# A change to a kernel

A Trainium2 kernel in raw Bass. Each change is traced through the code before it is run; then its result is given, and at the end why.

## The inputs

From the reference program:

~~~python
kernel_name = 'mk_decoder_postln_d1_seqx_r8_016e7c'
~~~

The reference program's inputs, by name, type and shape:

~~~text
x: float32 [16, 128, 256]
ctx_2048: float32 [16, 128, 256]
L0_attn_Wq: float32 [2048, 256]
L0_attn_Wk: float32 [2048, 256]
L0_attn_Wv: float32 [2048, 256]
L0_attn_Wa: float32 [2048, 256]
L0_attn_ba: float32 [2048]
L0_attn_Wb: float32 [16, 256]
L0_attn_bb: float32 [16]
L0_attn_Wg: float32 [2048, 256]
L0_attn_Wo: float32 [256, 2048]
L0_attn_qc_w: float32 [2048, 1, 4]
L0_attn_qc_b: float32 [2048]
L0_attn_kc_w: float32 [2048, 1, 4]
L0_attn_kc_b: float32 [2048]
L0_attn_vc_w: float32 [2048, 1, 4]
L0_attn_vc_b: float32 [2048]
L0_attn_ln_g: float32 [128]
L0_attn_ln_b: float32 [128]
L0_xattn_ssm_kernel: float32 [16, 256]
L0_xattn_D: float32 [16]
L0_ffn_gate_weight: float32 [64, 256]
L0_ffn_Wg: float32 [64, 176, 256]
L0_ffn_Wu: float32 [64, 176, 256]
L0_ffn_Wd: float32 [64, 256, 176]
L0_ffn_Sg: float32 [352, 256]
L0_ffn_Su: float32 [352, 256]
L0_ffn_Sd: float32 [256, 352]
~~~

## The kernel

This version passes the check below. Parts that the changes do not touch are left out, as marked.

~~~python
from contextlib import ExitStack
import concourse.bass as bass
import numpy as np
from concourse import mybir
FP32 = mybir.dt.float32
BF16 = mybir.dt.bfloat16
INT32 = mybir.dt.int32
UINT32 = mybir.dt.uint32
ALU = mybir.AluOpType
ACT = mybir.ActivationFunctionType
AXIS_X = mybir.AxisListType.X
P = 128
B, T, D = 16, 128, 256
H, DH = 16, 128
# ... lines 15 to 18 left out
DMA = 16
C = 16
NCHUNK = T // C
HK, HD2 = 16, 8
E, M, TOPK, GROUPS, TOPG, CAP = 64, 176, 6, 8, 3, 96
MS = 352
SLOTS = E * CAP
class Pool:
    def __init__(self, nc, ctx):
        self.nc, self.ctx, self.sems = nc, ctx, []
    def sb(self, name, shape, dt=FP32):
        return self.ctx.enter_context(self.nc.sbuf_tensor(name, shape, dt))
    def ps(self, name, shape):
        return self.ctx.enter_context(self.nc.psum_tensor(name, shape, FP32))
    def sem(self, name):
        self.sems.append(self.ctx.enter_context(self.nc.semaphore(name)))
        return self.sems[-1]
def clear(nc, sems):
    numbers = sorted(s.num for s in sems)
    assert numbers == list(range(numbers[0], numbers[-1] + 1))
    with nc.Block() as block:
        @block.sync
        def _(sp):
            sp.sem_clear(range(numbers[0], numbers[-1] + 1))
def projections(nc, xT, w_heads, waT, ba, wbT, bb_col, bb_row, a_dram, bv_dram, gram_dram, beta_dram):
    QB = 4
    NQ = B // QB
    KINDS = 3
    UNITS = NQ * KINDS
    K_SCALE, Q_SCALE = 1.0 / DH, float(DH) ** -0.5
    SET = 4
    SETS = H // SET
    with ExitStack() as ctx:
# ... lines 52 to 64 left out
        ident = m.sb("p1_ident", [P, P])
# ... lines 66 to 71 left out
        gram = [m.sb(f"p1_gram{i}", [P, QB, NCHUNK, 2, C]) for i in range(2)]
        bv = [m.sb(f"p1_bv{i}", [P, QB, P]) for i in range(2)]
        dec = [m.sb(f"p1_dec{i}", [P, SET, P]) for i in range(2)]
# ... lines 75 to 98 left out
        gram_out, bv_out, a_out = ([m.sem(f"p1_{n}_out{i}") for i in range(2)] for n in ("gram", "bv", "a"))
# ... lines 100 to 107 left out
        def _(sp):
# ... lines 109 to 112 left out
            sp.dma_start(ba_sb[:], ba.broadcast_to([3, H * P])).then_inc(consts, DMA)
# ... lines 114 to 117 left out
            with sp.Fori(0, SETS) as hs:
                for j in range(SET):
                    h = hs * SET + j
                    for n in range(NQ):
# ... lines 122 to 125 left out
                        sp.dma_start(a_dram[j * NQ + n, bass.ds(hs * SET, SET), :, :].rearrange("h t i -> t h i"),
                                     dec[i][:]).then_inc(a_out[i], DMA)
                        sp.wait_ge(bv_cp, at)
                        sp.dma_start(bv_dram[b0:b0 + QB, bass.ds(h, 1), :, :].rearrange("b h t i -> t (b h) i"),
                                     bv[i][:]).then_inc(bv_out[i], DMA)
                        sp.wait_ge(gram_k_cp, at)
                        sp.wait_ge(gram_q_cp, at)
                        sp.dma_start(gram_dram[b0:b0 + QB, bass.ds(h, 1), :, :].rearrange("b h t i -> t (b h) i"),
                                     gram[i][:].rearrange("p b c s e -> p b (c s e)")).then_inc(gram_out[i], DMA)
# ... lines 135 to 142 left out
        def _(pool):
            nc.gpsimd.memset(ones[:], 1.0).then_inc(made, 1)
            nc.gpsimd.memset(ones3[:], 1.0).then_inc(made, 1)
            nc.gpsimd.memset(ident[:], 0.0).then_inc(made, 1)
# ... lines 147 to 151 left out
            with pool.Fori(0, SETS) as hs:
                for j in range(SET):
# ... lines 154 to 163 left out
                    pool.wait_ge(proj_done, hs * (SET * UNITS) + (j + 1) * UNITS)
                    pool.wait_ge(conv_done, hs * (SET * UNITS) + (j + 1) * UNITS)
# ... lines 166 to 170 left out
        def _(pe):
# ... lines 172 to 185 left out
            def project(hs, j, n):
                for kind in range(KINDS):
                    u = n * KINDS + kind
                    if not first_units(hs, j, u):
                        pe.wait_ge(conv_done, hs * (SET * UNITS) + j * UNITS + u - 3)
# ... lines 191 to 203 left out
            def grams(hs, j, n):
                at = hs * (SET * NQ) + j * NQ + n
                pe.wait_ge(silu_done, hs * (SET * UNITS) + j * UNITS + (n + 1) * KINDS)
# ... lines 207 to 234 left out
        def _(act):
# ... lines 236 to 251 left out
            def sigmoid(hs, j, u):
# ... lines 253 to 256 left out
                else:
                    act.wait_ge(silu_done, hs * (SET * UNITS))
                nc.scalar.activation(sig[u % 2][:], y[u % 4][:], ACT.Sigmoid).then_inc(sig_done, 1)
            def copies(hs, j, n):
# ... lines 261 to 264 left out
                nc.scalar.activation(dec[i][:], ps_a[:], ACT.Sigmoid).then_inc(a_cp, 1)
# ... lines 266 to 288 left out
        def _(dve):
# ... lines 290 to 329 left out
            def head(hs, j):
                for n in range(NQ):
# ... lines 332 to 339 left out
                    for b in range(QB):
                        last = nc.vector.tensor_scalar(
                            bv[n % 2][:, b, :], ps_v[:, b, :],
                            beta_t[:, n * QB + b, bass.ds(hs * SET + j, 1)], None, ALU.mult)
                    last.then_inc(bv_cp, 1)
            for kind in range(KINDS):
                conv(0, 0, kind)
            with dve.Fori(0, SETS - 1) as hs:
                for j in range(SET):
                    head(hs, j)
            for j in range(SET):
# ... lines 351 to 363 stand in the diff
    PIECE = 2 * C
# ... lines 365 to 371 stand in the diff
        zo = [m.sb(f"p2_zo{g}", [P, 2, C, DH]) for g in range(GR)]
        dec = [m.sb(f"p2_dec{half}", [P, HALF, DH]) for half in range(2)]
        gd = [m.sb(f"p2_gd{g}", [P, C, 2 * C]) for g in range(GR)]
        beta = [m.sb(f"p2_beta{g}", [P, C]) for g in range(GR)]
        w = [m.sb(f"p2_w{g}", [P, C + 1, DH]) for g in range(GR)]
# ... lines 377 to 390 stand in the diff
        FILLS = len(Z_FILLS) + len(O_FILLS)
        O_BANK = 1
        DUNITS = HALF * 2
        zo_zero = m.sem("p2_zo_zero")
        cleared = m.sem("p2_cleared")
        lo_in = m.sem("p2_lo_in")
# ... lines 397 to 401 left out
        leaf_done = m.sem("p2_leaf_done")
        diag_z_made = m.sem("p2_diag_z_made")
        diag_o_made = m.sem("p2_diag_o_made")
        diag_z_used = m.sem("p2_diag_z_used")
        diag_o_used = m.sem("p2_diag_o_used")
        x_done = m.sem("p2_x_done")
        x_z_read = m.sem("p2_x_z_read")
# ... lines 409 to 414 stand in the diff
        mm_done = m.sem("p2_mm_done")
# ... lines 416 to 432 stand in the diff
        STEPS = ((HALF - 1) + (TRI - HALF) + HALF + TRI + 2 * HALF
                 + 2 + HALF * (2 * HALF - RZ - RO) + len(Z_FILLS)
                 + (HALF - 1) + (TRI - HALF) + HALF + TRI + 3 * HALF - 1 + 1)
        def pieces(c):
            return [(r, min(PIECE, c * C - r)) for r in range(0, c * C, PIECE)]
        def carried(c):
            return sum(len(pieces(before)) for before in range(c))
        def seq_rows(dram, g, t0, n):
            return dram[g * BG:(g + 1) * BG, :, bass.ds(t0, n), :].rearrange("b h t i -> (b h) t i")
        def following(c, g):
            return (c, g + 1) if g + 1 < GR else (c + 1, 0)
        @block.vector
        def _(dve):
            for g in range(GR):
                nc.vector.memset(zo[g][:], 0.0).then_inc(zo_zero, 1)
            def leaf(c, g):
# ... lines 449 to 462 left out
                                                               op0=ALU.mult, op1=ALU.add))
                def take_u(s):
                    return done(nc.vector.scalar_tensor_tensor(
                        out=w[g][:, 1 + s, :], in0=zo[g][:, 0, s, :], scalar=beta[g][:, s:s + 1],
                        in1=w[g][:, 1 + s, :], op0=ALU.mult, op1=ALU.subtract, reverse1=True))
# ... lines 468 to 475 stand in the diff
                        after(w_at)
                        dve.sem_inc(half_done, 1)
                        if at:
                            outputs(at - 1)
                    for r in range(-1, s):
                        if 0 < s < HALF:
                            after(max(z_at, w_at))
                            if r < 0:
                                z_at = mul(zo[g][:, 0, s, :], zo[g][:, 0, s, :], w[g][:, 0, :])
                            else:
                                z_at = add_scaled(zo[g][:, 0, s, :], w[g][:, 1 + r, :], gd[g][:, r, s:s + 1])
                        if s > 0:
                            after(max(o_at, w_at, u_at))
                            if r < 0:
                                o_at = mul(zo[g][:, 1, s - 1, :], zo[g][:, 1, s - 1, :], w[g][:, 0, :])
                            else:
                                o_at = add_scaled(zo[g][:, 1, s - 1, :], w[g][:, 1 + r, :], gd[g][:, r, C + s - 1:C + s])
                    if s < HALF:
                        after(z_at)
                        u_at = take_u(s)
                        after(max(z_at, o_at, u_at if s == HALF - 1 else 0))
                        if s == 0:
                            w_at = done(nc.vector.tensor_copy(w[g][:, 0, :], dec[0][:, 0, :]))
                        else:
                            w_at = mul(w[g][:, 0:1 + s, :], w[g][:, 0:1 + s, :],
                                       dec[0][:, s:s + 1, :].broadcast_to([P, 1 + s, DH]))
                for f in range(2):
                    h_at = mul(zo[g][:, f, HALF:, :], zo[g][:, f, HALF:, :], w[g][:, 0:1, :].broadcast_to([P, HALF, DH]))
                dve.wait_ge(hi_in, c * (GR * DMA) + (g + 1) * DMA)
                for f, rows in ((0, range(RZ, HALF)), (1, range(RO, HALF))):
                    for r in rows:
                        after(h_at)
                        for k in range(HALF):
                            h_at = add_scaled(zo[g][:, f, HALF + k, :], w[g][:, 1 + r, :],
# ... lines 510 to 515 stand in the diff
                    if fill < len(Z_FILLS) and Z_FILLS[fill][0] == k:
                        k0, k1 = Z_FILLS[fill]
                        fill += 1
                        dve.wait_ge(x_done, c * (GR * FILLS) + g * FILLS + fill)
                        after(h_at)
                        z_at = count[0] + 1
                        count[0] += 1
                        nc.vector.tensor_tensor(out=zo[g][:, 0, HALF + k0:HALF + k1, :],
                                                in0=zo[g][:, 0, HALF + k0:HALF + k1, :],
                                                in1=ps_x[:, (fill - 1) % 4, 0:k1 - k0, :], op=ALU.add).then_inc(step_done, 1)
                        after(z_at)
                        dve.sem_inc(x_z_read, 1)
                    for r in range(-1, k):
                        if 0 < k < HALF:
# ... lines 530 to 534 left out
                        if k > 0:
# ... lines 536 to 538 left out
                            else:
                                o_at = add_scaled(zo[g][:, 1, s - 1, :], w[g][:, 1 + HALF + r, :],
                                                  gd[g][:, HALF + r, C + s - 1:C + s])
                    if k < HALF:
                        after(z_at)
                        u_at = take_u(s)
                        if k == 0:
                            p_at = done(nc.vector.tensor_copy(pp[:, 0, :], dec[1][:, 0, :]))
                        else:
                            p_at = mul(pp[:, k, :], pp[:, k - 1, :], dec[1][:, k, :])
                            after(max(z_at, o_at))
                            w_at = mul(w[g][:, 1 + HALF:1 + s, :], w[g][:, 1 + HALF:1 + s, :],
                                       dec[1][:, k:k + 1, :].broadcast_to([P, k, DH]))
                mul(zo[g][:, 0, 0:1 + HALF, :], w[g][:, 0:1 + HALF, :], pp[:, HALF - 1:HALF, :].broadcast_to([P, 1 + HALF, DH]))
# ... lines 553 to 564 stand in the diff
                dve.wait_ge(x_done, (at + 1) * FILLS)
                nc.vector.tensor_tensor(out=pp[:].rearrange("p (b r) i -> p b r i", b=2), in0=ps_x[:, O_BANK:O_BANK + 2],
                                        in1=pp[:].rearrange("p (b r) i -> p b r i", b=2), op=ALU.mult).then_inc(o_seen, 1)
                dve.wait_ge(o_seen, at + 1)
                nc.vector.tensor_tensor(out=late, in0=late, in1=pp[:], op=ALU.add).then_inc(o_final, 1)
                dve.wait_ge(o_final, at + 1)
# ... lines 571 to 575 left out
        def _(pool):
            def load_half(c, g, half):
                pool.dma_start(dec[half][:], seq_rows(a_dram, g, c * C + half * HALF, HALF)).then_inc((lo_in, hi_in)[half], DMA)
            def load_gram(c, g):
                pool.dma_start(w[g][:, 1:, :], seq_rows(bv_dram, g, c * C, C)).then_inc(bv_in[g], DMA)
# ... lines 581 to 584 left out
            def store_o(at):
                g = at % GR
                pool.wait_ge(o_final, at + 1)
                pool.dma_start(seq_rows(o_dram, g, at // GR * C, C)[:, :, 0:DH], zo[g][:, 1]).then_inc(o_out[g], DMA)
# ... lines 589 to 592 left out
            for i in range(NTURN):
                nc.gpsimd.memset(turned[i][:], 0.0).then_inc(cleared, 1)
                nc.gpsimd.memset(gcol[i][:], 0.0).then_inc(cleared, 1)
            nc.gpsimd.memset(ident[:], 0.0).then_inc(cleared, 1)
            pool.wait_ge(cleared, 2 * NTURN + 1)
            nc.gpsimd.affine_select(out=ident[:], in_=ident[:], compare_op=ALU.not_equal, fill=1.0, base=0,
                                    pattern=[[-1, P]], channel_multiplier=1).then_inc(cleared, 1)
            pool.wait_ge(cleared, 2 * NTURN + 2)
            for c in range(NCHUNK):
                for g in range(GR):
                    at = c * GR + g
                    if at + 1 < LEAVES:
                        pool.wait_ge(half_done, at + 1)
                        load_half(*following(c, g), 0)
                    if at:
                        store_o(at - 1)
                    if at + 1 < LEAVES:
                        pool.wait_ge(leaf_done, at + 1)
                        load_half(*following(c, g), 1)
                    if c < ROUNDS:
                        pool.wait_ge(u_saved[g], (c + 1) * 2 * DMA)
                        if c + 1 < ROUNDS:
                            pool.wait_ge(kept[g], (c + 1) * 2)
                        pool.wait_ge(diag_o_used, (at + 1) * DUNITS + NDO)
                        load_gram(c + 1, g)
# ... lines 618 to 653 stand in the diff
                    pe.wait_ge(o_seen, c * GR + g)
                u = 0
                for j, (k0, k1) in enumerate(Z_FILLS):
                    if j == 4:
                        pe.wait_ge(x_z_read, c * (GR * len(Z_FILLS)) + g * len(Z_FILLS) + 1)
                    for k in range(k0, k1):
                        for q in range(2):
                            pe.wait_ge(diag_z_made, at + u + 1)
                            for e in range(DZ):
                                r = q * DZ + e
                                last = nc.tensor.matmul(ps_x[:, j % 4, k - k0, :], diag_z[u % NDZ][:, e, :], w[g][:, 1 + r, :],
# ... lines 665 to 676 stand in the diff
                for j, (k0, k1) in enumerate(O_FILLS):
                    for k in range(k0, k1):
                        for q in range(2):
                            pe.wait_ge(diag_o_made, at + u + 1)
                            for e in range(DO):
                                r = q * DO + e
                                last = nc.tensor.matmul(ps_x[:, O_BANK + j, k - k0, :], diag_o[u % NDO][:, e, :],
# ... lines 684 to 725 stand in the diff
        @block.scalar
        def _(act):
            act.wait_ge(cleared, 2 * NTURN + 2)
            def diagonals_o(c, g):
                at = c * (GR * DUNITS) + g * DUNITS
                act.wait_ge(half_done, c * GR + g + 1)
                for u in range(DUNITS):
                    k, r0 = u // 2, u % 2 * DO
                    act.wait_ge(diag_o_used, at + u + 1)
                    for e in range(DO):
                        last = nc.scalar.activation(diag_o[u % NDO][:, e, :], ident[:], ACT.Copy,
                                                    scale=gd[g][:, r0 + e, C + HALF + k:C + HALF + k + 1])
                    last.then_inc(diag_o_made, 1)
            def diagonal_z(c, g, u):
                at = c * (GR * DUNITS) + g * DUNITS
                k, r0 = u // 2, u % 2 * DZ
                if u == 0:
                    act.wait_ge(gd_in[g], c * (2 * DMA) + 2 * DMA)
                if at + u >= NDZ:
                    act.wait_ge(diag_z_used, at + u + 1 - NDZ)
                for e in range(DZ):
                    last = nc.scalar.activation(diag_z[u % NDZ][:, e, :], ident[:], ACT.Copy,
# ... lines 748 to 758 stand in the diff
                nc.scalar.copy(hist[g][:, c * C + HALF:(c + 1) * C, :], w[g][:, 1 + HALF:, :]).then_inc(kept[g], 1)
# ... lines 760 to 784 stand in the diff
            diagonals_o(NCHUNK - 1, 1)
        used = m.sems
    clear(nc, used)
class Steps:
    def __init__(self, eng, sem, base):
        self.eng, self.sem, self.base, self.n = eng, sem, base, 0
# ... lines 791 to 796 left out
def moments(nc, st, stats, mean, var, tmp, width):
# ... lines 798 to 804 left out
    half = st.done(nc.vector.tensor_scalar(mean, mean, 0.5, None, ALU.mult))
# ... lines 806 to 808 left out
    st.after(st.done(nc.vector.tensor_tensor(out=var, in0=var, in1=tmp, op=ALU.add)))
MOMENT_STEPS = 7
def attention_out(nc, x, xT, o_dram, wgT, woT, ln_g, ln_b, x1_dram, x1T_dram):
# ... lines 812 to 814 left out
    with ExitStack() as ctx:
# ... lines 816 to 820 left out
        ident = m.sb("p3_ident", [P, P])
# ... lines 822 to 824 left out
        on = [m.sb(f"p3_on{b}", [T, H, DH]) for b in range(PB)]
# ... lines 826 to 837 left out
        ps_t = [m.ps(f"p3_ps_t{i}", [DH, 4, T]) for i in range(2)]
# ... lines 839 to 850 left out
        turned, affine = m.sem("p3_turned"), m.sem("p3_affine")
# ... lines 852 to 861 left out
        def _(sp):
            sp.dma_start(xT_sb[:], xT.rearrange("(k p) t -> p k t", p=P)).then_inc(gate_in, DMA)
            sp.dma_start(wg[:], wgT.rearrange("(k p) c -> p k c", p=P)).then_inc(gate_in, DMA)
            for b in range(PB):
                sp.dma_start(o[b][:], o_dram[b, :, :, 0:DH].rearrange("h t i -> t h i")).then_inc(o_in[b], DMA)
            sp.dma_start(lg[:], ln_g).then_inc(consts, DMA)
            sp.dma_start(lb[:], ln_b).then_inc(consts, DMA)
            sp.dma_start(wo[:], woT.rearrange("(h i) n -> i h n", i=DH)).then_inc(consts, DMA)
            for b in range(PB):
                sp.dma_start(xr[b][:], x[b]).then_inc(x_in[b], DMA)
            with sp.Fori(1, PAIRS) as p:
                row = sp.snap(p * PB)
                for b in range(PB):
                    sp.wait_ge(normed, (p - 1) * PB + b + 1)
                    sp.dma_start(o[b][:], o_dram[bass.ds(row + b, 1), :, :, 0:DH].rearrange("a h t i -> t (a h) i")).then_inc(o_in[b], DMA)
# ... lines 877 to 883 left out
        def _(pool):
            nc.gpsimd.memset(ident[:], 0.0).then_inc(made, 1)
# ... lines 886 to 914 left out
        def _(pe):
# ... lines 916 to 927 left out
            def heads(p):
                for b in range(PB):
                    pe.wait_ge(normed, p * PB + b + 1)
                    for q in range(HEADS4):
# ... lines 932 to 935 left out
                        last.then_inc(turned, 1)
# ... lines 937 to 964 left out
        def _(act):
# ... lines 966 to 972 left out
            def affine_heads(p):
                for b in range(PB):
                    if b == 0 and not (isinstance(p, int) and p == 0):
                        act.wait_ge(out_mm, p * PB)
                    for q in range(HEADS4):
                        n = b * HEADS4 + q
                        act.wait_ge(turned, p * (PB * HEADS4) + n + 1)
                        nc.scalar.activation(y[b][:, 4 * q:4 * q + 4, :], ps_t[n % 2][:], ACT.Identity,
                                             bias=lb[:, 0:1], scale=lg[:, 0:1]).then_inc(affine, 1)
            def store(p):
                row = p * PB if isinstance(p, int) else act.snap(p * PB)
                for b in range(PB):
# ... lines 985 to 989 left out
                    nc.scalar.copy(x1t[b][:], ps_x[b][:, 0:KT, :]).then_inc(x1t_cp, 1)
# ... lines 991 to 1007 left out
        def _(dve):
            def normalize(p, st):
                for b in range(PB):
# ... lines 1011 to 1015 left out
                    dve.sem_inc(head_var, 1)
                for b in range(PB):
                    dve.wait_ge(head_rstd, p * PB + b + 1)
                    if not isinstance(p, int):
                        dve.wait_ge(turned, p * (PB * HEADS4))
# ... lines 1021 to 1027 left out
            def residual(p, st):
# ... lines 1029 to 1037 left out
                dve.sem_inc(row_var, 1)
# ... lines 1039 to 1048 left out
            dve.wait_ge(turned, PB * HEADS4)
# ... lines 1050 to 1057 left out
def long_conv(nc, ctxR, kpad, dcol, x1_dram, x1T_dram, kz_dram, x2_dram, x2T_dram):
    HPAIR = HK // 2
    PAIRC = HD2 * HD2
    with ExitStack() as ctx:
# ... lines 1062 to 1070 left out
        ident = m.sb("p4_ident", [P, P])
# ... lines 1072 to 1097 left out
        def _(sp):
# ... lines 1099 to 1119 left out
        def _(pool):
            nc.gpsimd.memset(ident[:], 0.0).then_inc(made, 1)
# ... lines 1122 to 1126 left out
            with pool.Fori(0, HPAIR) as hp:
                for j in range(2):
                    pool.wait_ge(head_free, hp * 2 + j + 1)
                    c0 = (hp * 2 + j) * HD2
                    for k in range(KT):
                        ck = c_sb[:, k, :, bass.ds(c0, HD2)]
                        nc.gpsimd.tensor_tensor(
                            out=prod[j][:, k].rearrange("p b (i j) -> p b i j", i=HD2),
                            in0=ck.unsqueeze(3).broadcast_to([P, B, HD2, HD2]),
                            in1=ck.unsqueeze(2).broadcast_to([P, B, HD2, HD2]), op=ALU.mult).then_inc(prod_done, 1)
# ... lines 1137 to 1140 left out
        def _(pe):
            pe.sem_inc(head_free, 2)
            with pe.Fori(0, HPAIR) as hp:
                for j in range(2):
# ... lines 1145 to 1159 left out
                    pe.sem_inc(head_free, 1)
# ... lines 1161 to 1176 left out
        def _(dve):
            dve.wait_ge(k_in, 2 * DMA)
            nc.vector.tensor_tensor(out=kz[:, P - 1:P], in0=kz[:, P - 1:P], in1=dk[:], op=ALU.add).then_inc(kz_add, 1)
            dve.sem_inc(bank_free, 4)
            dve.wait_ge(x1t_in, DMA)
            with dve.Fori(0, HPAIR) as hp:
                for j in range(2):
                    for c in range(KT):
# ... lines 1185 to 1188 left out
                        nc.vector.tensor_tensor(
                            out=wy[c][:].rearrange("p b (j i) -> p b j i", j=HD2),
                            in0=ps_y[n][:].rearrange("p a (b j i) -> p (a b) j i", j=HD2, i=HD2),
                            in1=stream.unsqueeze(2).broadcast_to([P, B, HD2, HD2]), op=ALU.mult).then_inc(bank_free, 1)
# ... lines 1193 to 1196 left out
            with dve.Fori(0, B // 2) as p:
# ... lines 1198 to 1207 left out
                dve.sem_inc(row_var, 1)
# ... lines 1209 to 1216 left out
        def _(act):
            with act.Fori(0, B // 2) as p:
# ... lines 1219 to 1222 left out
                for b in range(2):
                    act.wait_ge(x2t_out[b], p * DMA)
                    act.wait_ge(x2_turned, p * 2 + b + 1)
                    nc.scalar.copy(x2t[b][:].rearrange("p k t -> p (k t)"), ps_y[2 + b][:, 0, 0:D]).then_inc(x2t_cp, 1)
# ... lines 1227 to 1229 left out
def experts(nc, x2_dram, x2T_dram, gwT, sguT, sdT, wguT, wdT, buf_dram, eo_dram, out):
    NT = TOK // P
# ... lines 1232 to 1235 left out
    with ExitStack() as outer:
# ... lines 1237 to 1242 left out
        with ExitStack() as ctx:
# ... lines 1244 to 1259 left out
            t1, t2 = m.sb("p5_t1", [P, NT]), m.sb("p5_t2", [P, NT])
# ... lines 1261 to 1284 left out
            def _(sp):
# ... lines 1286 to 1291 left out
                sp.dma_start(buf_dram.rearrange("(a p r) n -> p a (r n)", p=P, r=8),
                             zeros[:].unsqueeze(1).broadcast_to([P, SLOTS // (8 * P), 8 * D])).then_inc(zeroed, DMA)
                sp.wait_ge(zeroed, DMA)
            @block.gpsimd
            def _(pool):
# ... lines 1297 to 1327 left out
            def _(pe):
# ... lines 1329 to 1363 left out
            def _(act):
                act.wait_ge(shifted, 1)
                nc.scalar.activation(score[:], a1[:], ACT.Exp).then_inc(exped, 1)
                with act.Fori(0, 4) as q:
                    for s in range(SM):
# ... lines 1369 to 1372 left out
                        nc.scalar.copy(gx[i][:], ps_g[i][:]).then_inc(gx_done, 1)
                        nc.scalar.copy(ux[i][:], ps_u[i][:]).then_inc(ux_done, 1)
# ... lines 1375 to 1379 left out
            def _(dve):
# ... lines 1381 to 1392 left out
                tt(out=a1[:], in0=ps_r[:], in1=by_tile(t1[:]), op=ALU.subtract).then_inc(shifted, 1)
# ... lines 1394 to 1426 left out
                dve.sem_inc(chosen, 1)
# ... lines 1428 to 1460 left out
        with ExitStack() as ctx:
            m = Pool(nc, ctx)
            NB = 4
            ident = m.sb("p5_ident", [P, P])
# ... lines 1465 to 1482 left out
            def _(sp):
# ... lines 1484 to 1495 left out
            def _(pool):
                nc.gpsimd.memset(ident[:], 0.0).then_inc(made, 1)
# ... lines 1498 to 1502 left out
                with pool.Fori(1, E // NB) as q:
                    r0 = pool.snap(q * (NB * CAP))
                    for i in range(NB):
                        pool.wait_ge(x_turned, (q - 1) * NB + i + 1)
                        pool.dma_start(xe[i][:], buf_dram[bass.ds(r0 + i * CAP, CAP), :]).then_inc(x_in[i], DMA)
            @block.tensor
            def _(pe):
# ... lines 1510 to 1544 left out
            def _(act):
                with act.Fori(0, E // NB) as q:
                    r0 = act.snap(q * (NB * CAP))
                    def store(i):
                        act.wait_ge(y_out[i], q * DMA)
                        act.wait_ge(down_mm, q * NB + i + 1)
                        nc.scalar.copy(yo[i][:], ps_y[i % 2][0:CAP, 0, :]).then_inc(y_cp, 1)
                        act.wait_ge(y_cp, q * NB + i + 1)
                        act.dma_start(eo_dram[bass.ds(r0 + i * CAP, CAP), :], yo[i][:]).then_inc(y_out[i], DMA)
# ... lines 1554 to 1563 left out
            def _(dve):
# ... lines 1565 to 1577 left out
        with ExitStack() as ctx:
# ... lines 1579 to 1593 left out
            def _(pool):
# ... lines 1595 to 1610 left out
            def _(dve):
                n_row = 2 * (1 + TOPK) + MOMENT_STEPS
                with dve.Fori(0, NT // NG) as q:
                    st = Steps(dve, steps, q * (2 * n_row))
                    for p in range(NG // 2):
# ... lines 1616 to 1640 left out
                        dve.sem_inc(row_var, 1)
# ... lines 1642 to 1648 left out
            def _(sp):
# ... lines 1650 to 1658 left out
def decoder_layer(nc, i, out):
    def scratch(name, *shape):
        return nc.dram_tensor(name, list(shape), FP32).ap()
    a, bv = scratch("decays", B, H, T, DH), scratch("beta_v", B, H, T, DH)
    gram, beta = scratch("gram", B, H, T, 2 * T), scratch("beta", B, H, T)
    hist = scratch("history", 2, T - C, P, DH)
    o = scratch("heads_out", B, H, T, DH + 32)
# ... lines 1666 to 1672 stand in the diff
            scratch("expert_in", SLOTS, D), scratch("expert_out", SLOTS, D), out)
def host_layout(i):
    def c(a):
        return np.ascontiguousarray(a)
    x = np.asarray(i["x"])
    g = {k[len("L0_attn_"):]: np.asarray(v) for k, v in i.items() if k.startswith("L0_attn_")}
# ... lines 1679 to 1707 left out
~~~

## The check

Each version is built for the chip and then run in the instruction-level simulator with its race detector on. The run must end, and the outputs must be finite and agree with the reference within bounds. A version can fail by a data race, a semaphore race, a deadlock, NaN or inf, wrong values, a read of memory that it has not written, or a refusal by the build. The simulator fills memory that was never written with NaN and refuses most reads of bytes that still belong to an earlier tile.

## Change 1, to the kernel above

~~~diff
--- before.py
+++ after.py
@@ -351,13 +351,14 @@
                 head(SETS - 1, j)
         used = m.sems
     clear(nc, used)
-def recurrence(nc, a_dram, bv_dram, gram_dram, beta_dram, hist_dram, o_dram):
+def recurrence(nc, a_dram, bv_dram, gram_dram, beta_dram, hist_dram, sums_dram, o_dram):
     GR = 2
     BG = B // GR
-    HU = H // 4
+    HU = H // 2
     UB = H // HU
     UNITS = BG * UB
-    NTURN = 8
+    NTURN = 4
+    QUADS = HU // 4
     HALF = C // 2
     OLD = T - 2 * C
     ROUNDS = NCHUNK - 1
@@ -365,7 +366,8 @@
     RZ = 6
     RO = 8
     LEAVES = GR * NCHUNK
-    ORDER = ((0, 3, 12, 10, 4), (3, ROUNDS, 14, 8, 5))
+    NZ = 4
+    TL = 2 * (UNITS // NTURN) + 1
     with ExitStack() as ctx:
         m = Pool(nc, ctx)
         hist = [m.sb(f"p2_hist{g}", [P, OLD, DH]) for g in range(GR)]
@@ -377,14 +379,14 @@
         pp = m.sb("p2_pp", [P, HALF, DH])
         turned = [m.sb(f"p2_turned{i}", [C + OLD, HU, DH]) for i in range(NTURN)]
         gcol = [m.sb(f"p2_gcol{i}", [C + OLD, HU, 2 * C]) for i in range(NTURN)]
-        z_turn = m.sb("p2_z_turn", [DH, P, 2 * C])
+        NS = 4
+        sums = [m.sb(f"p2_sums{i}", [P, UB * QUADS, DH]) for i in range(NS)]
         ident = m.sb("p2_ident", [P, P])
-        NDZ, NDO = 2, 2
+        NDZ, NDO = 4, 2
         DZ, DO = RZ // 2, RO // 2
         diag_z = [m.sb(f"p2_diag_z{i}", [P, DZ, P]) for i in range(NDZ)]
         diag_o = [m.sb(f"p2_diag_o{i}", [P, DO, P]) for i in range(NDO)]
-        ps_z = [m.ps(f"p2_ps_z{i}", [DH, H, 2 * C]) for i in range(2)]
-        ps_t = [m.ps(f"p2_ps_t{i}", [P, 4, DH]) for i in range(2)]
+        ps_z = [m.ps(f"p2_ps_z{i}", [P, UB * QUADS, DH]) for i in range(NZ)]
         ps_x = m.ps("p2_ps_x", [P, 4, 4, DH])
         Z_FILLS = ((0, 1), (1, 2), (2, 4), (4, 6), (6, 8))
         O_FILLS = ((0, 4), (4, 8))
@@ -409,6 +411,8 @@
         o_seen = m.sem("p2_o_seen")
         o_final = m.sem("p2_o_final")
         o_out = [m.sem(f"p2_o_out{g}") for g in range(GR)]
+        chunk_decay = m.sem("p2_chunk_decay")
+        FOLDS = 4
         hist_done = [m.sem(f"p2_hist_done{g}") for g in range(GR)]
         kept = [m.sem(f"p2_kept{g}") for g in range(GR)]
         turned_in = [m.sem(f"p2_turned_in{i}") for i in range(NTURN)]
@@ -416,17 +420,15 @@
         u_saved = [m.sem(f"p2_u_saved{g}") for g in range(GR)]
         hist_saved = [m.sem(f"p2_hist_saved{g}") for g in range(GR)]
         z_cp = m.sem("p2_z_cp")
-        t_done = m.sem("p2_t_done")
-        t_cp = m.sem("p2_t_cp")
-        zo_ready = [m.sem(f"p2_zo_ready{g}") for g in range(GR)]
-        TD = 2
-        TB = 2 * C // 4
+        z_out = [m.sem(f"p2_z_out{i}") for i in range(NS)]
+        zo_in = [m.sem(f"p2_zo_in{g}") for g in range(GR)]
+        ZB = BG // 2
         FREE = 1
         with nc.Block() as start:
             @start.sync
             def _(sp):
-                for sem in (*zo_ready, mm_done, z_cp, t_done, t_cp):
-                    sp.sem_inc(sem, FREE)
+                sp.sem_inc(mm_done, FREE)
+                sp.sem_inc(z_cp, NZ)
                 sp.sem_inc(diag_o_used, NDO)
         block = ctx.enter_context(nc.Block())
         TRI = HALF * (HALF + 1) // 2
@@ -468,8 +470,9 @@
                 dve.wait_ge(lo_in, c * (GR * DMA) + (g + 1) * DMA)
                 dve.wait_ge(bv_in[g], c * DMA + DMA)
                 dve.wait_ge(gd_in[g], c * (2 * DMA) + 2 * DMA)
-                dve.wait_ge(zo_ready[g], c + FREE)
                 dve.wait_ge(zo_zero, GR)
+                if c:
+                    dve.wait_ge(zo_in[g], c * (2 * DMA))
                 w_at = z_at = o_at = u_at = 0
                 for s in range(HALF + 1):
                     if s == HALF:
@@ -510,6 +513,8 @@
                                               gd[g][:, r, f * C + HALF + k:f * C + HALF + k + 1])
                 z_at = o_at = h_at
                 w_at = u_at = p_at = 0
+                if 0 < c < ROUNDS:
+                    decay_history(c, g)
                 fill = 0
                 for k in range(HALF + 1):
                     s = HALF + k
@@ -553,12 +558,23 @@
                 assert count[0] == STEPS, (count[0], STEPS)
                 after(count[0])
                 dve.sem_inc(leaf_done, 1)
-                if 0 < c < ROUNDS:
-                    dve.wait_ge(kept[g], c * 2)
-                    for r0, rows in pieces(c):
-                        nc.vector.tensor_tensor(out=hist[g][:, r0:r0 + rows], in0=hist[g][:, r0:r0 + rows],
-                                                in1=zo[g][:, 0, 0:1, :].broadcast_to([P, rows, DH]),
-                                                op=ALU.mult).then_inc(hist_done[g], 1)
+            def decay_history(c, g):
+                passed = [0]
+                def folded(out, in0, in1):
+                    nc.vector.tensor_tensor(out=out, in0=in0, in1=in1, op=ALU.mult).then_inc(chunk_decay, 1)
+                    passed[0] += 1
+                    dve.wait_ge(chunk_decay, ((c - 1) * GR + g) * FOLDS + passed[0])
+                folded(pp[:, 4:8, :], dec[1][:, 0:4, :], dec[1][:, 4:8, :])
+                folded(pp[:, 4:6, :], pp[:, 4:6, :], pp[:, 6:8, :])
+                folded(pp[:, 4, :], pp[:, 4, :], pp[:, 5, :])
+                folded(pp[:, 4, :], pp[:, 4, :], w[g][:, 0, :])
+                assert passed[0] == FOLDS
+                dve.wait_ge(kept[g], c * 2)
+                for r0, rows in pieces(c):
+                    nc.vector.tensor_tensor(out=hist[g][:, r0:r0 + rows], in0=hist[g][:, r0:r0 + rows],
+                                            in1=pp[:, 4:5, :].broadcast_to([P, rows, DH]),
+                                            op=ALU.mult).then_inc(hist_done[g], 1)
+                dve.wait_ge(hist_done[g], carried(c + 1))
             def outputs(at):
                 g = at % GR
                 late = zo[g][:, 1, HALF:C, :]
@@ -618,36 +634,58 @@
             store_o(LEAVES - 1)
             for g in range(GR):
                 pool.wait_ge(o_out[g], DMA * NCHUNK)
+            for i in range(NS):
+                pool.wait_ge(z_out[i], GR * ROUNDS * 2 * DMA)
         @block.sync
         def _(sp):
             def by_seq(g, r0, n):
                 return hist_dram[g, r0:r0 + n].rearrange("r p i -> p r i")
             for c in range(ROUNDS):
                 rows, t1 = (c + 1) * C, (c + 1) * 2 * C
+                known = c * C if c else HALF
                 for g in range(GR):
-                    sp.wait_ge(leaf_done, c * GR + g + 1)
-                    sp.dma_start(by_seq(g, c * C, HALF), zo[g][:, 0, 1:1 + HALF, :]).then_inc(u_saved[g], DMA)
-                    sp.dma_start(by_seq(g, c * C + HALF, HALF), w[g][:, 1 + HALF:, :]).then_inc(u_saved[g], DMA)
+                    at = c * GR + g
+                    def load_columns(u):
+                        n = at * UNITS + u
+                        b, h0 = u // UB, u % UB * HU
+                        if n >= NTURN:
+                            sp.wait_ge(mm_done, n - NTURN + 1 + FREE)
+                        sp.dma_start(gcol[u % NTURN][0:rows], gram_dram[g * BG + b, h0:h0 + HU, 0:rows, t1:t1 + 2 * C]
+                                     .rearrange("h r e -> r h e")).then_inc(turned_in[u % NTURN], DMA)
+                    def load_rows(u, r0, r1):
+                        sp.dma_start(turned[u % NTURN][r0:r1], hist_dram[g, r0:r1, u * HU:(u + 1) * HU]).then_inc(
+                            turned_in[u % NTURN], DMA)
                     for j, (r0, n) in enumerate(pieces(c)):
                         sp.wait_ge(hist_done[g], carried(c) + j + 1)
                         sp.dma_start(by_seq(g, r0, n), hist[g][:, r0:r0 + n]).then_inc(hist_saved[g], DMA)
-                    for u in range(UNITS):
-                        n = g * UNITS + u
-                        i = n % NTURN
-                        b, h0 = u // UB, u % UB * HU
-                        if c or n >= NTURN:
-                            sp.wait_ge(mm_done, c * (GR * UNITS) + n - NTURN + 1 + FREE)
-                        sp.dma_start(gcol[i][0:rows], gram_dram[g * BG + b, h0:h0 + HU, 0:rows, t1:t1 + 2 * C]
-                                     .rearrange("h r e -> r h e")).then_inc(turned_in[i], DMA)
-                        if u == 0:
-                            sp.wait_ge(u_saved[g], (c + 1) * 2 * DMA)
-                            if c:
-                                sp.wait_ge(hist_saved[g], carried(c + 1) * DMA)
-                        sp.dma_start(turned[i][0:rows], hist_dram[g, 0:rows, u * HU:(u + 1) * HU]).then_inc(turned_in[i], DMA)
+                    for u in range(NTURN):
+                        load_columns(u)
+                        if c:
+                            sp.wait_ge(hist_saved[g], carried(c + 1) * DMA)
+                            load_rows(u, 0, known)
+                    sp.wait_ge(leaf_done, at + 1)
+                    sp.dma_start(by_seq(g, c * C, HALF), zo[g][:, 0, 1:1 + HALF, :]).then_inc(u_saved[g], DMA)
+                    sp.dma_start(by_seq(g, c * C + HALF, HALF), w[g][:, 1 + HALF:, :]).then_inc(u_saved[g], DMA)
+                    sp.wait_ge(u_saved[g], (c + 1) * 2 * DMA)
+                    for u in range(NTURN):
+                        if not c:
+                            load_rows(u, 0, known)
+                        load_rows(u, known, rows)
+                    for u in range(NTURN, UNITS):
+                        load_columns(u)
+                        load_rows(u, 0, rows)
+                    sp.wait_ge(o_out[g], (c + 1) * DMA)
+                    if c + 1 < ROUNDS:
+                        sp.wait_ge(kept[g], (c + 1) * 2)
+                    for half in range(2):
+                        seqs = slice(half * ZB * H, (half + 1) * ZB * H)
+                        for i in range(NS):
+                            sp.wait_ge(z_out[i], (at * 2 + half + 1) * DMA)
+                        sp.dma_start(zo[g][seqs].rearrange("p f s i -> p (f s) i"), sums_dram[g, seqs]).then_inc(zo_in[g], DMA)
         @block.tensor
         def _(pe):
             pe.wait_ge(cleared, 2 * NTURN + 2)
-            def cross_z(c, g, between=lambda u: None):
+            def cross_z(c, g):
                 at = c * (GR * DUNITS) + g * DUNITS
                 pe.wait_ge(half_done, c * GR + g + 1)
                 if not (isinstance(c, int) and c == 0 and g == 0):
@@ -665,12 +703,9 @@
                                                         start=(r == 0), stop=(r == RZ - 1))
                             last.then_inc(diag_z_used, 1)
                             u += 1
-                            if not (k == k1 - 1 and q == 1):
-                                between(u)
                     pe.wait_ge(diag_z_used, at + u)
                     pe.sem_inc(x_done, 1)
-                    between(u)
-            def cross_o(c, g, between=lambda u: None):
+            def cross_o(c, g):
                 at = c * (GR * DUNITS) + g * DUNITS
                 pe.wait_ge(x_z_read, c * (GR * len(Z_FILLS)) + g * len(Z_FILLS) + 3)
                 u = 0
@@ -684,42 +719,23 @@
                                                         w[g][:, 1 + r, :], start=(r == 0), stop=(r == RO - 1))
                             last.then_inc(diag_o_used, 1)
                             u += 1
-                            between(u)
                     pe.wait_ge(diag_o_used, at + u + NDO)
                     pe.sem_inc(x_done, 1)
             cross_z(0, 0)
-            for c0, c1, o_units, first, z_units in ORDER:
-                with pe.Fori(c0, c1) as c:
-                    for g in range(GR):
-                        def history(u):
-                            n = g * UNITS + u
-                            i = n % NTURN
-                            k = g * BG + u // UB
-                            pe.wait_ge(turned_in[i], c * (GR * UNITS // NTURN * TD * DMA) + (n // NTURN + 1) * TD * DMA)
-                            pe.wait_ge(z_cp, (c * (GR * BG) + k - 1 if k >= 2 else c * (GR * BG)) + FREE)
-                            for h in range(HU):
-                                last = nc.tensor.matmul(ps_z[k % 2][:, u % UB * HU + h, :], turned[i][:, h, :],
-                                                        gcol[i][:, h, :], start=True, stop=True)
-                            last.then_inc(mm_done, 1)
-                        todo = list(range(UNITS))
-                        def history_past(units):
-                            def between(u):
-                                if todo and u > units:
-                                    history(todo.pop(0))
-                            return between
-                        cross_o(c, g, history_past(o_units))
-                        for _ in range(min(first, len(todo))):
-                            history(todo.pop(0))
-                        cross_z(*following(c, g), history_past(z_units))
-                        for u in todo:
-                            history(u)
-                        pe.wait_ge(z_cp, c * (GR * BG) + (g + 1) * BG + FREE)
-                        for t in range(TB):
-                            k = g * TB + t
-                            pe.wait_ge(t_cp, (c * (GR * TB) + k - 1 if k >= 2 else c * (GR * TB)) + FREE)
-                            for e in range(4):
-                                last = nc.tensor.transpose(ps_t[t % 2][:, e, :], z_turn[:, :, t * 4 + e], ident[:])
-                            last.then_inc(t_done, 1)
+            with pe.Fori(0, ROUNDS) as c:
+                for g in range(GR):
+                    cross_o(c, g)
+                    for u in range(UNITS):
+                        k = g * BG + u // UB
+                        pe.wait_ge(turned_in[u % NTURN], c * (GR * TL * DMA) + (g * TL + 3 + 2 * (u // NTURN)) * DMA)
+                        pe.wait_ge(z_cp, c * (GR * BG) + k + 1)
+                        for q in range(QUADS):
+                            for h in range(4):
+                                last = nc.tensor.matmul(ps_z[k % NZ][h * 2 * C:(h + 1) * 2 * C, u % UB * QUADS + q, :],
+                                                        gcol[u % NTURN][:, q * 4 + h, :], turned[u % NTURN][:, q * 4 + h, :],
+                                                        start=True, stop=True)
+                        last.then_inc(mm_done, 1)
+                    cross_z(*following(c, g))
             cross_o(NCHUNK - 1, 0)
             cross_z(NCHUNK - 1, 1)
             cross_o(NCHUNK - 1, 1)
@@ -748,11 +764,15 @@
                                                 scale=gd[g][:, r0 + e, HALF + k:HALF + k + 1])
                 last.then_inc(diag_z_made, 1)
             def batch_row(c, g, b):
-                k = g * BG + b
-                act.wait_ge(mm_done, c * (GR * UNITS) + (k + 1) * UB + FREE)
-                if b == 0:
-                    act.wait_ge(t_done, c * (GR * TB) + g * TB + FREE)
-                nc.scalar.copy(z_turn[:, b * H:(b + 1) * H, :], ps_z[k % 2][:]).then_inc(z_cp, 1)
+                at = c * GR + g
+                k = at * BG + b
+                act.wait_ge(mm_done, (k + 1) * UB + FREE)
+                if k >= NS:
+                    act.wait_ge(z_out[b % NS], k // NS * DMA)
+                nc.scalar.copy(sums[b % NS][:], ps_z[b % NZ][:]).then_inc(z_cp, 1)
+                act.wait_ge(z_cp, k + 1 + NZ)
+                act.dma_start(sums_dram[g, b * H:(b + 1) * H].rearrange("(q h) e i -> (h e) q i", h=4),
+                              sums[b % NS][:]).then_inc(z_out[b % NS], DMA)
             def keep(c, g):
                 act.wait_ge(leaf_done, c * GR + g + 1)
                 nc.scalar.copy(hist[g][:, c * C:c * C + HALF, :], zo[g][:, 0, 1:1 + HALF, :]).then_inc(kept[g], 1)
@@ -760,25 +780,16 @@
             for u in range(DUNITS):
                 diagonal_z(0, 0, u)
             for c in range(ROUNDS):
-                rows_after = (2, 2, 2, 8, 12, 16, 16, 16) if c < 3 else (2, 2, 9, 13, 16, 16, 16, 16)
                 for g in range(GR):
                     diagonals_o(c, g)
+                    for u in range(NDZ):
+                        diagonal_z(*following(c, g), u)
                     if c + 1 < ROUNDS:
                         keep(c, g)
-                    todo = list(range(BG))
-                    for u in range(DUNITS):
+                    for b in range(BG):
+                        batch_row(c, g, b)
+                    for u in range(NDZ, DUNITS):
                         diagonal_z(*following(c, g), u)
-                        while todo and rows_after[todo[0]] == u + 1:
-                            batch_row(c, g, todo.pop(0))
-                    assert not todo
-                    act.wait_ge(o_out[g], c * DMA + DMA)
-                    act.wait_ge(u_saved[g], c * (2 * DMA) + 2 * DMA)
-                    for t in range(TB):
-                        act.wait_ge(t_done, c * (GR * TB) + g * TB + t + 1 + FREE)
-                        nc.scalar.copy(zo[g][:].rearrange("p f s i -> p (f s) i")[:, 4 * t:4 * t + 4, :],
-                                       ps_t[t % 2][:]).then_inc(t_cp, 1)
-                    act.wait_ge(t_cp, c * (GR * TB) + (g + 1) * TB + FREE)
-                    act.sem_inc(zo_ready[g], 1)
             diagonals_o(NCHUNK - 1, 0)
             for u in range(DUNITS):
                 diagonal_z(NCHUNK - 1, 1, u)
@@ -1666,7 +1677,7 @@
     x1, x1T = scratch("x1", B, T, D), scratch("x1T", D, TOK)
     x2, x2T = scratch("x2", B, T, D), scratch("x2T", D, TOK)
     projections(nc, i["xT"], i["w_heads"], i["waT"], i["ba"], i["wbT"], i["bb_col"], i["bb_row"], a, bv, gram, beta)
-    recurrence(nc, a, bv, gram, beta, hist, o)
+    recurrence(nc, a, bv, gram, beta, hist, scratch("history_sums", 2, P, 2 * C, DH), o)
     attention_out(nc, i["x"], i["xT"], o, i["wgT"], i["woT"], i["ln_g"], i["ln_b"], x1, x1T)
     long_conv(nc, i["ctxR"], i["kpad"], i["dcol"], x1, x1T, scratch("filters", HK, 3 * P), x2, x2T)
     experts(nc, x2, x2T, i["gwT"], i["sguT"], i["sdT"], i["wguT"], i["wdT"],
~~~

### Trace

**Step 1. The diff, hunk by hunk.**
- Hunk 1: `recurrence` gains `sums_dram`. `HU` goes 4→8, so `UB`=2 and `UNITS`=16. `NTURN` goes 8→4 and `QUADS`=2.
- Hunk 2: `ORDER` goes; `NZ`=4 and `TL`=9 arrive.
- Hunk 3: `z_turn` and `ps_t` go. `sums[4]` arrives, `NDZ` becomes 4, and `ps_z` becomes four tiles [128,4,128].
- Hunks 4 and 5: `t_done`, `t_cp`, `zo_ready` go; `chunk_decay`, `z_out`, `zo_in` arrive. The start block sets `mm_done`=1 and `z_cp`=4.
- Hunks 6 to 8, vector: the leaf waits on `zo_in`; `decay_history` moves the history product ahead of `leaf_done`.
- Hunk 9, pool tail and sync: new final waits, and a new load order with prefetch, ending in loads of `zo`.
- Hunks 10 and 11, tensor: one loop; the matmul operands are swapped and outputs go to 32-partition strips.
- Hunks 12 and 13, scalar: `batch_row` copies to `sums` and stores to DRAM; the order of `diagonal_z` and `keep` changes.
- Hunk 14: the call passes a DRAM scratch [2,128,32,128].

**Step 2. Space.** `turned` is 4×4 KiB against 8×2 KiB before; `gcol` is 4×1 KiB against 8×0.5 KiB. `z_turn` gives back 16 KiB. `sums` takes 8 KiB and `diag_z` 3 KiB more, so SBUF shrinks. PSUM: each `ps_z` tile is 4·128·4 = 2 KiB, one bank; four of them plus the four of `ps_x` make eight. It fits.

**Step 3. History matmul.** `lhsT` is `gcol[...][:, q*4+h, :]`, [112,32]; the moving operand is `turned`, [112,128]; the output is partitions 32h to 32h+31 by 128 columns. The Trainium skill's TensorE page takes the column tile from the output's start partition, 0/32/64/96, which fits. `start=True` clears bits only, and each region is written once by one matmul, so no partial sum is lost. Heads: `u % UB * QUADS + q` with h gives head 4·(2(u%2)+q)+h = 8(u%2)+4q+h, which matches `h0` and the store's `(q h)`. Indices agree.

**Step 4. `turned_in` and `mm_done`.** Per slot and (c,g): one column load and two row loads for the first unit, then two loads for each of three more: 3+6 = 9 = `TL`. At c=0, g=0, u=0 the PE waits 3·16; at u=4, 5·16; at u=15, 9·16. At c=3, g=1, u=0: 3·18·16+(9+3)·16. At n=4 sync waits `mm_done` ≥ 2, which is unit 0 finished. Reuse of a slot is covered for n ≥ 4.

**Step 5. `ps_z` and `sums`.** PE unit K (global row) waits `z_cp` ≥ K+1 with 4 preloaded, so row K−4 is copied. Row 0 passes, row 4 needs copy 0, row 111 needs copy 107. `batch_row` waits `mm_done` ≥ 2(k+1)+1. The `sums` slot waits `z_out` ≥ (k//4)·16, so only one store per semaphore is in flight. Sync's `(at*2+half+1)*DMA` is the same count; the last is 28·16, as pool's final wait says. No two engines share a bank.

**Step 6. Does the new decay hold?** The old factor was `zo[:,0,0]` = w0·pp[7]. The new one folds `dec[1]` 8→4→2→1 and multiplies by `w[g][:, 0, :]`, the same product. `hi_in` is waited before it, and `outputs(at - 1)`, the earlier user of `pp`, ended at its `o_final` wait. Each fold waits `chunk_decay`. `pp[4]` is rewritten only after `dve.wait_ge(hist_done[g], carried(c + 1))`. Closed.

**Step 7. Refill of `zo`.** Readers before the refill: the `u_saved` DMA, `keep`, `store_o`. Sync waits `u_saved`, `kept` and `o_out` before the `zo_in` DMA, and the leaf waits `c * (2 * DMA)`. The reuse of `sums_dram` in the next chunk follows a leaf that has waited on `zo_in`. Ordered.

**Step 8. Can sync wait for ever on `o_out`?** `store_o(at)` runs in pool's iteration at+1, after the half of leaf at+1. For (0,0) that is leaf (0,1), which needs no `zo_in`. For (0,1) it is leaf (1,0), which needs `zo_in[0]` = 32, issued in sync's (0,0) turn. `outputs(at)` needs `cross_o(at)`, which the PE runs before that round's history. No cycle appears. On the scalar queue `batch_row` precedes `diagonal_z` units 4 to 15, and the PE likewise runs history before `cross_z`.

**Step 9. What orders the first prefetch?** The removed sync code began each round with `sp.wait_ge(leaf_done, c * GR + g + 1)` and only then loaded `gcol`. Leaf (0,0) needs `x_done`, and the PE starts with `pe.wait_ge(cleared, 2 * NTURN + 2)`. The old load was therefore ordered behind pool's clears.

The new sync code at c=0, g=0: `pieces(0)` is empty, so no `hist_done` wait. Next comes `for u in range(NTURN): load_columns(u)`. There n = 0..3 and `if n >= NTURN` is false, so no `mm_done` wait runs either. `if c:` is false. The four DMAs into `gcol[u % NTURN][0:rows]`, rows = 16, are issued with no wait at all inside the block. `leaf_done` is waited only afterwards.

Pool meanwhile executes `nc.gpsimd.memset(gcol[i][:], 0.0).then_inc(cleared, 1)` in the same `nc.Block`, covering all 112 partitions, among them partitions 0 to 15.

**Step 10. Could something else order the two?** The start block touches only `mm_done`, `z_cp` and `diag_o_used`; it precedes both accesses and orders neither against the other. Pool lines 589 to 592 are left out. A wait there on `turned_in` would have hung the earlier version, whose loads came only after `leaf_done` and hence after `cleared`; those lines are unchanged. The sync block is printed whole and has no wait on `cleared`. The Trainium skill's overview page says engines run in parallel and meet only through semaphores, so nothing separates a sync-queue DMA from a GpSimd memset. The overlap is two writes to the same bytes of `gcol[0..3]`, partitions 0 to 15.

If the memset landed last, the gram columns of the first four units would be zeros and the sums wrong. The missing order itself does not depend on timing.

**Step 11. Weighing.** Counts, heads, banks, decay, the `zo` refill and deadlock all close. The moved `load_columns` at c=0, g=0 lost the order it had through `leaf_done` and gained none. It comes at the very start of the recurrence, ahead of any value comparison, and is unordered on every schedule. The forecast is a data race on `gcol` between pool's memset and sync's first column loads; wrong values would be only a later consequence.

Verdict before the run: it fails with a data race (chance of passing: 4 in 100).

### Result

The version failed with a data race.

~~~text
RaceCondition: Single-core race (core 0)
WRITE(p2_gcol0) without proper synchronization with prior op WRITE(p2_gcol0) that updates p2_turned_in0 to 16, but this WRITE only waited on p2_turned_in0 >= 0. The prior op is SDMA packets on HWDGE queue of SP (qSPDynamicHW) engines 0,1,2,3,4,5,6,7,8,9,10,11,12,13,14,15 (#199 on engine 0).
Prior Instruction I-11894 :  SP DMACopy out=[dt.float32@p2_gcol0_set:[[256, 16], [32, 8], [1, 32]]] in=[dt.float32@gram_set+32:[[256, 16], [32768, 8], [1, 32]]] queue=qSPDynamicHW mode=Copy oob_is_err=True cce_op=AluOpType.bypass single_packet=False ant_dge_precooked=True  update:S[p2_turned_in0]+=16
Current Instruction I-11699 :  PL Memset out=[dt.float32@p2_gcol0_set:[[256, 112], [1, 256]]] mode=Const constant=0  update:S[p2_cleared]++1
  Fi
~~~

## Trying a fix

Step 9 found it. The prior write, I-11894, is sync's first column load into p2_gcol0, raising p2_turned_in0 to 16; the current one, I-11699, is pool's memset, whose wait on that semaphore is 0. The message is cut after "Fi". Sync needs a wait on `cleared` before its loads.

~~~diff
--- before.py
+++ after.py
@@ -641,4 +641,5 @@
             def by_seq(g, r0, n):
                 return hist_dram[g, r0:r0 + n].rearrange("r p i -> p r i")
+            sp.wait_ge(cleared, 2 * NTURN + 2)
             for c in range(ROUNDS):
                 rows, t1 = (c + 1) * C, (c + 1) * 2 * C
~~~

With `NTURN` = 4 the wait asks for 10: eight memsets of `turned` and `gcol`, the one of `ident`, and the `affine_select`. All four early `gcol` loads then follow the clears. Pool issues these clears before its loop, and the printed ones need nothing from this sync block, so a deadlock is unlikely. No memory or semaphore is added. The remaining risk is a second fault in the new `zo` or `sums` path that the race hid. Chance of passing: 88 in 100.

The patched version passed the check.

The pass confirms that the added wait closes the race and that no second fault shows in the simulator; the patched version was not run on a chip. It cures the fault. It gives up only the overlap of the first prefetch with pool's clears; the prefetches of later rounds stay. The wait also covers `ident`, which these loads do not use. It could stand in `load_columns` instead, where `n >= NTURN` is false.

## Why change 1 failed

The deciding rule is from the Trainium skill's overview page: engines meet only through semaphores, and unsynchronised access to the same memory is a real hazard. Before the change, the loads stood behind `sp.wait_ge(leaf_done, c * GR + g + 1)`, which reached pool's clears through the first leaf and the PE. On a chip. A late memset would zero loaded gram columns and give wrong sums (not run).

The trace in hindsight. The forecast before the run was right. Step 9 decided it: it followed the first trip, found every guard before the first `gcol` load false, and named the removed chain through `leaf_done` and `cleared`. Recounted and holding: 9 loads per slot and turn, `mm_done` ≥ 2 at n=4, 28·16 for `z_out`, eight PSUM banks, 16 of 112 partitions overlapping. Step 10 argued around the left-out lines 589 to 592; the message's wait of `>= 0` shows that no wait on `turned_in` there protected the memset. Step 5's sentence "No two engines share a bank" is false as written: the PE writes each `ps_z` bank and the scalar engine reads it. What keeps them apart is order, through `mm_done` and `z_cp`, which step 5 itself counts. The patched version passed with only the one wait added; that settles nothing about the chip.

To carry over. When a load is moved ahead of a wait to prefetch, run the first trip with every `if` guard evaluated, and check whether the wait left behind was also the only order between the load and another engine's initial clear of that buffer.
